# A change to a kernel

A Trainium2 kernel in raw Bass. Each change is traced through the code before it is run; then its result is given, and at the end why.

## The inputs

From the reference program:

~~~python
kernel_name = 'mk_flamingo_gated_d1_seqx_r8_1c1614'
~~~

The reference program's inputs, by name, type and shape:

~~~text
x: float32 [64, 128, 128]
ctx_512: float32 [64, 77, 64]
g_xattn: float32 [1]
g_ffn: float32 [1]
L0_xattn_Wq: float32 [128, 128]
L0_xattn_bq: float32 [128]
L0_xattn_Wk: float32 [64, 128]
L0_xattn_bk: float32 [128]
L0_xattn_Wv: float32 [64, 128]
L0_xattn_bv: float32 [128]
L0_xattn_Wo: float32 [128, 128]
L0_xattn_bo: float32 [128]
L0_ffn_Wg: float32 [128, 8]
L0_ffn_bg: float32 [8]
L0_ffn_W1: float32 [8, 128, 512]
L0_ffn_b1: float32 [8, 512]
L0_ffn_W2: float32 [8, 512, 128]
L0_ffn_b2: float32 [8, 128]
~~~

## The kernel

This version passes the check below. Parts that the changes do not touch are left out, as marked.

~~~python
from contextlib import ExitStack
import concourse.bass as bass
from concourse import mybir
F32 = mybir.dt.float32
F32R = mybir.dt.float32r
BF16 = mybir.dt.bfloat16
I32 = mybir.dt.int32
ALU = mybir.AluOpType
ACT = mybir.ActivationFunctionType
AX = mybir.AxisListType
HEADS = 16
DK = 8
EPS = 1e-5
HI = 64
LK = 78
# ... lines 16 to 18 left out
def flamingo(nc, x, ctx_in, g_xattn, g_ffn, Wq, bq, Wk, bk, Wv, bv, Wo, bo, Wg, bg, W1, b1, W2, b2, out):
    B, T, D = x.shape
    KV, DC = ctx_in.shape[1:]
    CB = 4
    QUADS = B // CB
    XB = 8
    LOADS = B // XB
    HALF = HEADS // 2
    RK = KV - HI
    RR = HALF * RK
    CH = 4
    PAIR = 2 * DK
    CT = 2 * PAIR
    SCALE = float(1.0 / (DK ** 0.5))
    E, _, F = W1.shape
    FC = F // 128
    TILE = 256
    SUB = TILE // 128
    TILES = 2 * B * T // TILE + E
# ... lines 38 to 43 stand in the diff
    O_W2 = F + FC
    O_B2 = O_W2 + FC * D
    BUNDLE = O_B2 + D
# ... lines 47 to 54 stand in the diff
            return es.enter_context(nc.psum_tensor(name, shape, dt))
        def sem(name):
            return es.enter_context(nc.semaphore(name))
        ident = sb("ident", [128, 128])
# ... lines 59 to 66 left out
        gate = sb("gate", [128, 2])
# ... lines 68 to 97 left out
        rank_e = sb("rank_e", [T, E])
        ones = sb("ones", [T, T], BF16)
        before = sb("before", [T, T], BF16)
# ... lines 101 to 105 left out
        top = sb("top", [T, B, 2])
        onehot = sb("onehot", [T, XB, 2, E])
        chosen = sb("chosen", [T, XB + 1, E], BF16)
        weight = sb("weight", [T, B, 2])
        row_stat = sb("row_stat", [T, B])
        base = sb("base", [T, E])
        region = sb("region", [T, E])
        place = sb("place", [T, XB, E])
        slot_f = sb("slot_f", [T, XB, 2])
        labels = sb("labels", [T, XB, 2, 2], I32)
# ... lines 116 to 140 stand in the diff
                size *= d
            view = space[:, start:start + size]
            if len(dims) == 2:
                return view.rearrange("p (a b) -> p a b", b=dims[1])
# ... lines 145 to 157 stand in the diff
        xgT = late_keys[:, 4 * F:4 * F + 2 * TILE].rearrange("p (u s) -> p u s", u=2)
        xgT_low = late_keys[:, 4 * F + 2 * TILE:4 * F + 4 * TILE].rearrange("p (u s) -> p u s", u=2)
        s_ps = ps("s_ps", [T, 4, 512])
        pair_ps = ps("pair_ps", [128, 2, 512])
        av_ps = ps("av_ps", [T, 512])
# ... lines 163 to 168 stand in the diff
        kv_weights_in = sem("kv_weights_in")
# ... lines 170 to 188 left out
        turn_sb = sem("turn_sb")
# ... lines 190 to 192 left out
        s_done = sem("s_done")
        max_done = sem("max_done")
        less_done = sem("less_done")
        exp_done = sem("exp_done")
        ptA_ps = sem("ptA_ps")
        ptB_ps = sem("ptB_ps")
        ptA_sb = sem("ptA_sb")
        ptB_sb = sem("ptB_sb")
        av_done = sem("av_done")
# ... lines 202 to 204 left out
        cc_done = sem("cc_done")
        xbo_done = sem("xbo_done")
        x2_done = sem("x2_done")
        logit_done = sem("logit_done")
# ... lines 209 to 216 left out
        chain = sem("chain")
        pool_passed = sem("pool_passed")
# ... lines 219 to 223 left out
        route = sem("route")
# ... lines 225 to 230 stand in the diff
        scattered = [sem(f"scattered{u}") for u in range(ROWS_DEEP)]
        xg_in = [sem(f"xg_in{u}") for u in range(2)]
# ... lines 233 to 236 left out
        xgT_ps = sem("xgT_ps")
        xgT_high = sem("xgT_high")
        xgT_sb = sem("xgT_sb")
        h_ps = sem("h_ps")
# ... lines 241 to 247 stand in the diff
        res_chain = sem("res_chain")
        res_done = sem("res_done")
# ... lines 250 to 257 stand in the diff
        KM_IN = 16 * HEADS
        def steps(eng, step):
            for k in range(FIRST, START * XB):
                step(k, k % XB, k // XB)
# ... lines 262 to 268 stand in the diff
        def has_turn(k):
            return has(k, 0) or has(k, 3) or has(k, 5)
        def group(u, turn):
            return turn - 1 if u >= 5 else turn - 2
# ... lines 273 to 280 left out
        def quad(k, u, turn):
            late_half = u // CB
            return turn * 2 + (1 + late_half), turn + late_half, u % CB
        def has_quad(k):
            return not isinstance(k, int) or 0 <= k // CB + 1 < QUADS
# ... lines 286 to 299 stand in the diff
        def _(sp):
            def load_ctx(c, u):
                if c >= 2:
                    sp.wait_ge(ctxT_ps, c - 1)
                src = ctx_in[c * CB:(c + 1) * CB]
                sp.dma_start(ctx_rows[:, u, :, 0:DC], src.rearrange("b p d -> p b d")).then_inc(ctx_rows_in[u], 16)
# ... lines 306 to 337 left out
            for c in range(QUADS):
# ... lines 339 to 341 left out
                    load_ctx(c + 2, c % 2)
# ... lines 343 to 375 stand in the diff
                sp.dma_start(picked[:, u], expert_out[bass.ds(c * (RB * T * 2), RB * T * 2), :].rearrange(
# ... lines 377 to 383 left out
        def _(pool):
            made = [0]
            def make(instruction):
                made[0] += 1
                instruction.then_inc(const_made, 1)
                pool.wait_ge(const_made, made[0])
# ... lines 390 to 397 left out
            def routing_consts(k):
                if k == 0:
                    make(nc.gpsimd.memset(ones[:, :], 1.0))
                    make(nc.gpsimd.affine_select(out=before[:, :], in_=ones[:, :], compare_op=ALU.is_gt, fill=0.0,
                                                 base=0, pattern=[[1, T]], channel_multiplier=-1))
# ... lines 403 to 422 stand in the diff
                    pool.wait_ge(var_done, k + 2)
                    if isinstance(k, int) and k == -1:
                        pool.wait_ge(masks_made, 4)
                    nc.gpsimd.sem_inc(pool_passed)
# ... lines 427 to 450 left out
                if has(k, 21):
# ... lines 452 to 455 left out
                    nc.gpsimd.sem_inc(pool_passed)
                    for c in range(2):
                        nc.gpsimd.indirect_dma_start(
                            out=routed, out_offset=bass.IndirectOffsetOnAxis(
                                ap=nrow[:, d, c, D + 1:D + 2].bitcast(I32), axis=0),
                            in_=nrow[:, d, c, 0:D + 1], in_offset=None).then_inc(scattered[d], 16)
# ... lines 462 to 477 stand in the diff
            act.dma_start(wk[DC:DC + 1, :], bk.rearrange("(a n) -> a n", a=1)).then_inc(kv_weights_in, 16)
# ... lines 479 to 483 left out
            act.dma_start(gate[:, 0:1], g_xattn.partition_broadcast(128)).then_inc(gates_done, 16)
            act.dma_start(gate[:, 1:2], g_ffn.partition_broadcast(128)).then_inc(gates_done, 16)
# ... lines 486 to 572 left out
            def tile_step(k, u):
                if has_tile(k, 0):
                    act.wait_ge(xgT_ps, k + 1)
                    if has_tile(k, 2):
                        act.wait_ge(h_ps, k - 1)
                    nc.scalar.activation(xgT[:, u, :], misc_ps[:, 0:TILE], ACT.Copy).then_inc(xgT_high, 1)
                if has_tile(k, 1):
                    v = 1 - u
                    act.wait_ge(h_ps, k)
                    act.wait_ge(w2_done, k)
                    if has_tile(k, 3):
                        act.wait_ge(y_ps, k - 2)
# ... lines 585 to 591 stand in the diff
                              xs[:, bass.ds(i * RB, RB), :]).then_inc(res_out, 16)
            act.wait_ge(res_out, 16 * (B // RB))
        @block.vector
        def _(dve):
# ... lines 596 to 608 left out
            nc.vector.tensor_copy(
                v_rest[:, :, :, :, :].rearrange("p u b x (c s d) -> p (u b x) c s d", s=2, d=PAIR)[:, :, :, 1],
                restmask[:, :].rearrange("p (c d) -> p c d", d=PAIR).unsqueeze(1).broadcast_to(
                    [RR, 2 * CB * 2, CH, PAIR])).then_inc(masks_made, 1)
# ... lines 613 to 618 stand in the diff
                    dve.wait_ge(s_done, 2 * b + (x + 1))
                    at(dve, less_done, 2 * b + (x - 1))
                    nc.vector.tensor_reduce(
                        mx[:, x, :],
                        s_ps[:, 2 * x:2 * x + 2, 0:CH * LK].rearrange("q t (r k) -> q t r k", k=LK)[:, :, :, 0:KV],
                        AX.X, ALU.max).then_inc(max_done, 1)
# ... lines 625 to 682 left out
                def routing_end(g):
# ... lines 684 to 704 left out
                    if u == 3:
                        dve.wait_ge(route, first + 21)
                        nc.vector.tensor_reduce(slot_f[:, :, :], onehot[:, :, :, :], AX.X, ALU.add).then_inc(route, 1)
                    if u == 4:
# ... lines 709 to 711 left out
                        nc.vector.tensor_copy(labels[:, :, :, 0], result_row[:, bass.ds(g * XB, XB), :]).then_inc(route, 1)
                def places(g):
# ... lines 714 to 723 stand in the diff
                if has(k, 2):
# ... lines 725 to 817 left out
                if has(k, 20):
                    g, j, d, uses = row_of(u, turn, 20)
# ... lines 820 to 825 stand in the diff
                    low = w1_low[:, e * F:(e + 1) * F]
                    nc.vector.tensor_tensor(low.bitcast(F32R), low, experts[:, e, 0:F], ALU.subtract).then_inc(w1_split, 1)
                if has_quad(k):
                    c, _, phase = quad(k, u, turn)
                    if phase == 0:
                        dve.wait_ge(ctxT_sb, c + 1)
                        at(dve, v_rest_ps, c)
                        rows = ctxT[:, :].rearrange("p (b k) -> p b k", b=CB)
                        nc.vector.tensor_copy(
                            ctx_pairs[:, :, :].rearrange("p b (i k) -> p b i k", i=2),
                            rows[:, :, 0:HI].unsqueeze(2).broadcast_to([DC + 1, CB, 2, HI])).then_inc(copies_done, 1)
# ... lines 837 to 925 stand in the diff
                    dve.wait_ge(picked_in[u], i * 16 + 16)
# ... lines 927 to 936 left out
        def _(pe):
# ... lines 938 to 944 left out
            def quad_read(k, u, turn):
# ... lines 946 to 950 left out
                if phase == 2:
                    pe.wait_ge(v_even_done, c + 1)
# ... lines 953 to 958 stand in the diff
# ... lines 959 to 961 left out
                    pe.wait_ge(km_in[half], (turn if u == 0 else turn + 1) * KM_IN)
# ... lines 963 to 965 left out
                    for n, (qpart, kpart) in enumerate(((0, 0), (1, 0), (0, 1))):
                        for t in range(4):
                            rows = slice(32 * t, 32 * t + 32)
                            last = nc.tensor.matmul(s_ps[:, t, 0:CH * LK], qst[rows, v, qpart, :],
                                                    km[rows, half, kpart, j].rearrange("p r k -> p (r k)"),
# ... lines 971 to 982 stand in the diff
# ... lines 983 to 1016 left out
                if has_quad(k):
# ... lines 1018 to 1041 left out
                    if phase == 3:
# ... lines 1043 to 1047 left out
                        last.then_inc(v_rest_ps, 1)
                if has(k, 1):
# ... lines 1050 to 1056 stand in the diff
                if has_turn(k):
                    if has(k, 2):
                        pe.wait_ge(ptB_sb, 2 * k - 2)
# ... lines 1060 to 1073 left out
                if has_turn(k):
                    if has_quad(k):
                        quad_read(k, u, turn)
# ... lines 1077 to 1082 stand in the diff
                        last = nc.tensor.matmul(misc_ps[:, 0:T], wq[:, :], tT[:, 0:T], start=True, stop=True)
                    if has(k, 3):
                        last = nc.tensor.matmul(misc_ps[:, T:2 * T], tT[:, T:2 * T], wo[:, :], start=True, stop=True)
                    if has(k, 5):
                        if isinstance(k, int) and k == 5:
# ... lines 1088 to 1093 stand in the diff
                if has(k, 2):
# ... lines 1095 to 1097 left out
                    last.then_inc(back_ps, 1)
# ... lines 1099 to 1103 left out
            def tile_step(k, u):
                if has_tile(k, 0):
                    pe.wait_ge(xg_in[u], (k // 2) * 16 + 16 if isinstance(k, int) else (k - u) * 8 + 16)
# ... lines 1107 to 1112 stand in the diff
                    pe.wait_ge(xgT_sb, k)
                    pe.wait_ge(w1_done, 2 * k)
                    if has_tile(k, 3):
                        pe.wait_ge(h_sb, (k - 2) * FC)
                    for c in range(FC):
                        dst = st_ps[:, v, c // 2, (c % 2) * TILE:(c % 2 + 1) * TILE]
                        high = w1_now[:, v, c * 128:(c + 1) * 128]
                        low = w1_low_now[:, v, c * 128:(c + 1) * 128]
                        nc.tensor.matmul(dst, high, xgT[:, v, :], start=True, stop=False)
                        nc.tensor.matmul(dst, low, xgT[:, v, :], start=False, stop=False)
                        last = nc.tensor.matmul(dst, high, xgT_low[:, v, :], start=False, stop=True)
                    last.then_inc(h_ps, 1)
                if has_tile(k, 2):
                    pe.wait_ge(h_sb, (k - 1) * FC)
                    pe.wait_ge(w2_done, k - 1)
                    if has_tile(k, 4):
                        pe.wait_ge(y_done, k - 3)
                    for s_ in range(SUB):
                        for c in range(FC):
                            last = nc.tensor.matmul(pair_ps[:, u, s_ * D:(s_ + 1) * D],
                                                    hT[:, u, c, s_ * 128:(s_ + 1) * 128],
# ... lines 1134 to 1141 stand in the diff
def kernel(**inputs):
# ... lines 1143 to 1156 left out
~~~

## The check

Each version is built for the chip and then run in the instruction-level simulator with its race detector on. The run must end, and the outputs must be finite and agree with the reference within bounds. A version can fail by a data race, a semaphore race, a deadlock, NaN or inf, wrong values, a read of memory that it has not written, or a refusal by the build. The simulator fills memory that was never written with NaN and refuses most reads of bytes that still belong to an earlier tile. The race detector takes semaphore waits and drains, with what follows from them, as order. Queue order serves between TensorE's matmuls and transposes, except in the row-tile case below; on another engine it does not order a compute instruction's write after an earlier compute instruction's read, whatever the distance. It also counts as data races, when nothing orders them, two engines on one PSUM bank and 32-partition quadrant, reads included; two matmuls from different row tiles of one tiling mode into one bank and quadrant; and two Pool instructions in which different Q7 cores both read or both write the same 16 partitions, the cores being counted from each operand's start partition. A wait on an engine's compute instruction covers its earlier compute instructions. Most reads of SBUF or PSUM bytes last written under another tensor's name are refused, padding included.

## Change 1, to the kernel above

~~~diff
--- before.py
+++ after.py
@@ -38,6 +38,9 @@
     ROWS_DEEP = 8
     REGION = B * T + TILE
     ROUTE = 26
+    Y_DEEP = 8
+    EARLY = 40
+    EARLY_GROUPS = 6
     RB = 4
     PICKS = 4
     O_B1 = F
@@ -47,8 +50,8 @@
     NORMS = B + 8
     es = ExitStack()
     with es:
-        routed = nc.dram_tensor("routed", (E * REGION + 2 * TILE, D + 1), F32, kind="Internal").ap()
-        expert_out = nc.dram_tensor("expert_out", (2 * B * T + 2 * TILE, D), F32, kind="Internal").ap()
+        routed = nc.dram_tensor("routed", (E * REGION + E * TILE, D + 1), F32, kind="Internal").ap()
+        expert_out = nc.dram_tensor("expert_out", (2 * B * T + 2 * E * TILE, D), F32, kind="Internal").ap()
         def sb(name, shape, dt=F32):
             return es.enter_context(nc.sbuf_tensor(name, shape, dt))
         def ps(name, shape, dt=F32):
@@ -116,25 +119,28 @@
         scale_now = sb("scale_now", [T, XB])
         shift_now = sb("shift_now", [T, XB])
         nrow = sb("nrow", [T, ROWS_DEEP, 2, D + 2])
-        ntile = sb("ntile", [T, E])
-        ntile_i = sb("ntile_i", [T, E], I32)
-        cum = sb("cum", [T, 2, E])
-        first_row = sb("first_row", [T, E])
-        row_step = sb("row_step", [1, E - 1])
+        tiles_f = sb("tiles_f", [T, E])
+        tiles_i = sb("tiles_i", [T, E], I32)
+        whole = sb("whole", [T, E])
+        up_to = sb("up_to", [T, E, E])
+        up_to_tiles = sb("up_to_tiles", [T, E, E])
+        cum = sb("cum", [T, 2 * E])
+        rest_first = sb("rest_first", [T, E])
+        first_row = sb("first_row", [T, 2 * E + 1])
+        row_step = sb("row_step", [T, 2 * E])
+        expert_step = sb("expert_step", [T, 2 * E])
+        reached = sb("reached", [T, 2 * E])
+        reached_by = sb("reached_by", [T, 2 * E])
+        tile_no = sb("tile_no", [T, 1])
+        tile_rows = sb("tile_rows", [T, 1])
+        tile_f = sb("tile_f", [T, 2])
+        tile_table = sb("tile_table", [1, 2, 2, TILES], I32)
         fill_row = sb("fill_row", [1, E], I32)
-        tile_no = sb("tile_no", [1, TILES])
-        spare = sb("spare", [1, TILES])
-        reached = sb("reached", [1, TILES, E])
-        row_steps = sb("row_steps", [1, TILES, E - 1])
-        row_f = sb("row_f", [1, TILES])
-        spare_by = sb("spare_by", [1, TILES])
-        tile_f = sb("tile_f", [1, TILES])
-        tile_row = sb("tile_row", [1, TILES], I32)
-        tile_expert = sb("tile_expert", [1, TILES], I32)
-        empty = sb("empty", [128, 2, SUB, D + 1])
+        empty = sb("empty", [128, SUB, D])
+        empty_label = sb("empty_label", [128, 2 * E, SUB], I32)
         result_row = sb("result_row", [T, B, 2], I32)
         row_first = sb("row_first", [128, 2, SUB], I32)
-        row_now = sb("row_now", [128, 2, SUB], I32)
+        row_now = sb("row_now", [128, Y_DEEP, SUB], I32)
         def part(space, start, *dims):
             size = 1
             for d in dims:
@@ -145,13 +151,13 @@
             return view.rearrange("p (a b c) -> p a b c", b=dims[1], c=dims[2])
         O_XG = max(2 * BUNDLE + 2 * FC * TILE, PICKS * RB * 2 * D)
         O_YB = O_XG + 2 * SUB * (D + 1)
-        late = sb("late", [128, O_YB + 2 * SUB * D])
+        late = sb("late", [128, O_YB + Y_DEEP * SUB * D])
         v_pairs = late[:, 0:2 * CB * HALF * CT].rearrange("p (u b j c) -> p u b j c", u=2, b=CB, j=HALF)
         wbuf = part(late, 0, 2, BUNDLE)
         hT = part(late, 2 * BUNDLE, 2, FC, TILE)
         picked = part(late, 0, PICKS, RB, 2 * D)
         xg = part(late, O_XG, 2, SUB, D + 1)
-        yb = part(late, O_YB, 2, SUB, D)
+        yb = part(late, O_YB, Y_DEEP, SUB, D)
         late_keys = km[:, :, :, :, :, :].rearrange("p u t b r k -> p (u t b r k)")
         w1_now = late_keys[:, 0:2 * F].rearrange("p (u f) -> p u f", u=2)
         w1_low_now = late_keys[:, 2 * F:4 * F].rearrange("p (u f) -> p u f", u=2)
@@ -163,6 +169,8 @@
         misc_ps = ps("misc_ps", [128, 512])
         turned_rows = pair_ps[:, 1, T:4 * T]
         count_ps = s_ps[:, 2, CH * LK + 8:CH * LK + 8 + (XB + 1) * E]
+        last_count_ps = av_ps[:, 0:(XB + 1) * E]
+        table_ps = [misc_ps[0:1, 2 * T + 16:2 * T + 16 + 2 * TILES], av_ps[0:1, T:T + 2 * TILES]]
         st_ps = s_ps[:, :, :].rearrange("p (v c) n -> p v c n", v=2)
         const_made = sem("const_made")
         masks_made = sem("masks_made")
@@ -225,6 +233,7 @@
         count_done = sem("count_done")
         fill_known = sem("fill_known")
         filled = sem("filled")
+        tile_columns = sem("tile_columns")
         table_done = sem("table_done")
         row_x = sem("row_x")
         row_label = sem("row_label")
@@ -241,7 +250,7 @@
         h_sb = sem("h_sb")
         y_ps = sem("y_ps")
         y_done = sem("y_done")
-        y_out = [sem(f"y_out{u}") for u in range(2)]
+        y_out = [sem(f"y_out{u}") for u in range(Y_DEEP)]
         row_first_done = sem("row_first_done")
         row_now_done = sem("row_now_done")
         picked_in = [sem(f"picked_in{u}") for u in range(PICKS)]
@@ -250,8 +259,9 @@
         res_out = sem("res_out")
         block = es.enter_context(nc.Block())
         FIRST = -CB
-        LAST_STEP = B + 21
-        ALL_CONSTS = 15
+        LATE = B + 5
+        LATE_STEPS = 16
+        ALL_CONSTS = 19
         SPLIT = 16
         START = 4
         TURNS = B // XB - 1 - START
@@ -262,7 +272,7 @@
             with eng.Fori(0, TURNS) as i:
                 for u in range(XB):
                     step(i * XB + (START * XB + u), u, i + START)
-            for k in range(B - XB, LAST_STEP):
+            for k in range(B - XB, LATE):
                 step(k, k % XB, k // XB)
         def has(k, lag):
             return not isinstance(k, int) or 0 <= k - lag < B
@@ -286,14 +296,15 @@
         def half_of(u, lag):
             b = (u - lag) % XB
             return (b // CB) % 2, b % CB
-        def tile_steps(eng, step):
-            for k in range(4):
-                step(k, k % 2)
-            with eng.Fori(0, (TILES - 4) // 2) as i:
-                for u in range(2):
-                    step(i * 2 + (4 + u), u)
-            for k in range(TILES, TILES + 2):
-                step(k, k % 2)
+        def tile_steps(eng, step, tile_step, body):
+            for t in range(LATE_STEPS):
+                step(LATE + t, (LATE + t) % XB, (LATE + t) // XB)
+                tile_step(t, t % body)
+            with eng.Fori(0, (TILES - LATE_STEPS) // body) as i:
+                for u in range(body):
+                    tile_step(i * body + (LATE_STEPS + u), u)
+            for t in range(TILES, TILES + 2):
+                tile_step(t, t % body)
         def has_tile(k, lag):
             return not isinstance(k, int) or 0 <= k - lag < TILES
         @block.sync
@@ -343,33 +354,42 @@
                 mask_keys(c, c % 2)
                 if c in (2, 3, 5, 7):
                     load_experts((2, 3, 5, 7).index(c))
+            def load_tile(table, i, u):
+                idx = tile_table[0:1, table, 0, i:i + 1] if isinstance(i, int) else tile_table[0:1, table, 0, bass.ds(i, 1)]
+                row = sp.value_load(idx, min_val=0, max_val=E * REGION + (E - 1) * TILE)
+                if not isinstance(i, int) or i >= 2:
+                    sp.wait_ge(xgT_ps, i - 1)
+                    sp.wait_ge(row_first_done, i - 1)
+                sp.dma_start(xg[:, u], routed[bass.ds(row, TILE), :].rearrange("(p s) d -> p s d", s=SUB)).then_inc(xg_in[u], 16)
+            def fill(row, n):
+                rows = routed[bass.ds(row, TILE), :].rearrange("(p s) d -> p s d", s=SUB)
+                sp.dma_start(rows[:, :, 0:D], empty[:, :, :]).then_inc(filled, 16)
+                with nc.allow_non_contiguous_dma("one place per row"):
+                    sp.dma_start(rows[:, :, D:D + 1], empty_label[:, n, :].bitcast(F32).unsqueeze(2)).then_inc(filled, 16)
             sp.wait_ge(const_made, ALL_CONSTS)
-            for u in range(2):
-                sp.dma_start(routed[E * REGION + u * TILE:E * REGION + (u + 1) * TILE, :].rearrange(
-                    "(p s) d -> p s d", s=SUB), empty[:, u]).then_inc(filled, 16)
+            for n in range(E):
+                fill(E * REGION + n * TILE, E + n)
+            sp.wait_ge(table_done, 1)
+            for u in range(ROWS_DEEP):
+                sp.wait_ge(scattered[u], 32 * EARLY_GROUPS)
+            for i in range(LATE_STEPS):
+                load_tile(0, i, i % 2)
             sp.wait_ge(fill_known, 1)
             for e in range(E):
                 row = sp.value_load(fill_row[0:1, e:e + 1], min_val=0, max_val=E * REGION - TILE)
-                sp.dma_start(routed[bass.ds(row, TILE), :].rearrange("(p s) d -> p s d", s=SUB),
-                             empty[:, e % 2]).then_inc(filled, 16)
-            sp.wait_ge(filled, 16 * (E + 2))
-            sp.wait_ge(table_done, 1)
+                fill(row, e)
+            with sp.Fori(0, (EARLY - LATE_STEPS) // 2) as i:
+                for u in range(2):
+                    load_tile(0, i * 2 + (u + LATE_STEPS), u)
+            sp.wait_ge(filled, 16 * 4 * E)
+            sp.wait_ge(table_done, 2)
             for u in range(ROWS_DEEP):
                 sp.wait_ge(scattered[u], 32 * (B // ROWS_DEEP))
-            def load_tile(i, u):
-                row = sp.value_load(tile_row[0:1, i:i + 1] if isinstance(i, int) else tile_row[0:1, bass.ds(i, 1)],
-                                    min_val=0, max_val=E * REGION + TILE)
-                if not isinstance(i, int):
-                    sp.wait_ge(xgT_ps, i - 1)
-                    sp.wait_ge(row_first_done, i - 1)
-                sp.dma_start(xg[:, u], routed[bass.ds(row, TILE), :].rearrange("(p s) d -> p s d", s=SUB)).then_inc(xg_in[u], 16)
-            for u in range(2):
-                load_tile(u, u)
-            with sp.Fori(0, TILES // 2 - 1) as i:
+            with sp.Fori(0, (TILES - EARLY) // 2) as i:
                 for u in range(2):
-                    load_tile(i * 2 + (u + 2), u)
-            for u in range(2):
-                sp.wait_ge(y_out[u], 16 * SUB * (TILES // 2))
+                    load_tile(1, i * 2 + (u + EARLY), u)
+            for u in range(Y_DEEP):
+                sp.wait_ge(y_out[u], 16 * SUB * (TILES // Y_DEEP))
             def load_picked(c, u):
                 if not isinstance(c, int):
                     sp.wait_ge(res_done, (c - (PICKS - 1)) * RB)
@@ -403,20 +423,25 @@
                 if k == 1:
                     make(nc.gpsimd.iota(rank_e[:, :], pattern=[[-1, E]], base=E, channel_multiplier=0,
                                         allow_small_or_imprecise_dtypes=True))
-                    make(nc.gpsimd.iota(tile_no[:, :], pattern=[[1, TILES]], base=0, channel_multiplier=0,
+                    make(nc.gpsimd.iota(tile_no[:, :], pattern=[[0, 1]], base=0, channel_multiplier=1,
                                         allow_small_or_imprecise_dtypes=True))
+                    make(nc.gpsimd.iota(tile_rows[:, :], pattern=[[0, 1]], base=0, channel_multiplier=TILE,
+                                        allow_small_or_imprecise_dtypes=True))
+                    make(nc.gpsimd.iota(first_row[:, 2 * E:2 * E + 1], pattern=[[0, 1]], base=E * REGION - 2 * B * T,
+                                        channel_multiplier=0, allow_small_or_imprecise_dtypes=True))
+                    make(nc.gpsimd.memset(expert_step[:, :], 1.0))
+                    make(nc.gpsimd.memset(expert_step[:, E - 1:E], 1.0 - E))
+                    make(nc.gpsimd.memset(expert_step[:, 2 * E - 1:2 * E], 0.0))
                     make(nc.gpsimd.iota(base[:, :], pattern=[[REGION, E]], base=0, channel_multiplier=0,
                                         allow_small_or_imprecise_dtypes=True))
                     make(nc.gpsimd.iota(region[:, :], pattern=[[REGION, E]], base=0, channel_multiplier=0,
                                         allow_small_or_imprecise_dtypes=True))
-                    make(nc.gpsimd.iota(spare[:, :], pattern=[[0, TILES // 2], [TILE, 2]], base=E * REGION,
-                                        channel_multiplier=0, allow_small_or_imprecise_dtypes=True))
                 if k == 2:
                     make(nc.gpsimd.iota(result_row[:, :, :], pattern=[[2 * T, B], [1, 2]], base=0,
                                         channel_multiplier=2))
-                    make(nc.gpsimd.memset(empty[:, :, :, :], 0.0))
+                    make(nc.gpsimd.memset(empty[:, :, :], 0.0))
                 if k == 3:
-                    make(nc.gpsimd.iota(empty[:, :, :, D].bitcast(I32), pattern=[[TILE, 2], [1, SUB]],
+                    make(nc.gpsimd.iota(empty_label[:, :, :], pattern=[[TILE, 2 * E], [1, SUB]],
                                         base=2 * B * T, channel_multiplier=SUB))
             def step(k, u, turn):
                 if has_norm(k):
@@ -462,16 +487,23 @@
                 if isinstance(k, int):
                     routing_consts(k)
             steps(pool, step)
-            with pool.Fori(0, TILES // 2) as i:
-                for u in range(2):
-                    k = i * 2 + u
-                    pool.wait_ge(row_now_done, k + 1)
-                    pool.wait_ge(y_done, k + 1)
-                    nc.gpsimd.sem_inc(pool_passed)
-                    for s_ in range(SUB):
-                        nc.gpsimd.indirect_dma_start(
-                            out=expert_out, out_offset=bass.IndirectOffsetOnAxis(ap=row_now[:, u, s_:s_ + 1], axis=0),
-                            in_=yb[:, u, s_, :], in_offset=None).then_inc(y_out[u], 16)
+            def results(k, u):
+                pool.wait_ge(row_now_done, k + 1)
+                pool.wait_ge(y_done, k + 1)
+                nc.gpsimd.sem_inc(pool_passed)
+                for s_ in range(SUB):
+                    nc.gpsimd.indirect_dma_start(
+                        out=expert_out, out_offset=bass.IndirectOffsetOnAxis(ap=row_now[:, u, s_:s_ + 1], axis=0),
+                        in_=yb[:, u, s_, :], in_offset=None).then_inc(y_out[u], 16)
+            for t in range(LATE_STEPS):
+                step(LATE + t, (LATE + t) % XB, (LATE + t) // XB)
+                if t >= 3:
+                    results(t - 3, (t - 3) % Y_DEEP)
+            for t in range(LATE_STEPS - 3, LATE_STEPS):
+                results(t, t % Y_DEEP)
+            with pool.Fori(0, (TILES - LATE_STEPS) // Y_DEEP) as i:
+                for u in range(Y_DEEP):
+                    results(i * Y_DEEP + (LATE_STEPS + u), u)
         @block.scalar
         def _(act):
             act.dma_start(wk[0:DC, :], Wk).then_inc(kv_weights_in, 16)
@@ -585,7 +617,8 @@
                     for c in range(FC):
                         nc.scalar.activation(hT[:, v, c, :], st_ps[:, v, c // 2, (c % 2) * TILE:(c % 2 + 1) * TILE],
                                              ACT.Gelu_apprx_tanh, bias=wbuf[:, v, O_B1 + c:O_B1 + c + 1]).then_inc(h_sb, 1)
-            tile_steps(act, tile_step)
+            act.wait_ge(s_done, 2 * B)
+            tile_steps(act, step, tile_step, 2)
             with act.Fori(0, B // RB) as i:
                 act.wait_ge(res_done, i * RB + RB)
                 act.dma_start(out[bass.ds(i * RB, RB)].rearrange("b p d -> p b d"),
@@ -613,6 +646,47 @@
             for half in range(2):
                 nc.vector.memset(km[:, half, :, :, :, :].bitcast(F32), 0.0).then_inc(masks_made, 1)
             nc.vector.memset(chosen[:, XB, :], 0.0).then_inc(masks_made, 1)
+            made = [0]
+            def link(instruction):
+                made[0] += 1
+                instruction.then_inc(chain, 1)
+                dve.wait_ge(chain, made[0])
+            def early_table(n):
+                early = cum[:, 0:E]
+                early_first = first_row[:, 0:E]
+                if n == 0:
+                    dve.wait_ge(route, (EARLY_GROUPS - 1) * ROUTE + 20)
+                    link(nc.vector.tensor_tensor(tiles_f[:, :], base[:, :], region[:, :], ALU.subtract))
+                    link(nc.vector.tensor_copy(tiles_i[:, :], tiles_f[:, :]))
+                    link(nc.vector.tensor_scalar(tiles_i[:, :], tiles_i[:, :], TILE.bit_length() - 1, None,
+                                                 ALU.arith_shift_right))
+                    link(nc.vector.tensor_tensor(up_to[:, :, :], rank_e[:, :].unsqueeze(1).broadcast_to([T, E, E]),
+                                                 rank_e[:, :].unsqueeze(2).broadcast_to([T, E, E]), ALU.is_ge))
+                if n == 1:
+                    link(nc.vector.tensor_copy(whole[:, :], tiles_i[:, :]))
+                    link(nc.vector.tensor_tensor(up_to_tiles[:, :, :], up_to[:, :, :],
+                                                 whole[:, :].unsqueeze(1).broadcast_to([T, E, E]), ALU.mult))
+                    link(nc.vector.tensor_reduce(early, up_to_tiles[:, :, :], AX.X, ALU.add))
+                if n == 2:
+                    link(nc.vector.tensor_tensor(early_first, early, whole[:, :], ALU.subtract))
+                    link(nc.vector.scalar_tensor_tensor(out=early_first, in0=early_first, scalar=-float(TILE),
+                                                        in1=region[:, :], op0=ALU.mult, op1=ALU.add))
+                    link(nc.vector.scalar_tensor_tensor(out=rest_first[:, :], in0=whole[:, :], scalar=float(TILE),
+                                                        in1=region[:, :], op0=ALU.mult, op1=ALU.add))
+                if n == 3:
+                    link(nc.vector.tensor_tensor(row_step[:, 0:E - 1], first_row[:, 1:E], first_row[:, 0:E - 1],
+                                                 ALU.subtract))
+                    link(nc.vector.tensor_scalar(reached[:, 0:E - 1], cum[:, 0:E - 1], tile_no[:, 0:1], None, ALU.is_le))
+                    link(nc.vector.tensor_tensor(reached_by[:, 0:E - 1], reached[:, 0:E - 1], row_step[:, 0:E - 1],
+                                                 ALU.mult))
+                if n == 4:
+                    link(nc.vector.tensor_reduce(tile_f[:, 0:1], reached_by[:, 0:E - 1], AX.X, ALU.add))
+                    link(nc.vector.tensor_tensor(tile_f[:, 0:1], tile_f[:, 0:1], tile_rows[:, :], ALU.add))
+                    nc.vector.tensor_reduce(tile_f[:, 1:2], reached[:, 0:E - 1], AX.X, ALU.add).then_inc(tile_columns, 1)
+                if n == 6:
+                    nc.vector.tensor_copy(tile_table[:, 0, :, :], table_ps[0].rearrange("p (a n) -> p a n", a=2)
+                                          ).then_inc(table_done, 1)
+                    dve.wait_ge(table_done, 1)
             def step(k, u, turn):
                 def maxima(x):
                     b = k - 1
@@ -714,10 +788,11 @@
                     first = g * ROUTE
                     dve.wait_ge(count_done, g + 1)
                     dve.wait_ge(route, first + 18)
-                    nc.vector.tensor_tensor(place[:, :, :], count_ps[:, 0:XB * E].rearrange("p (b e) -> p b e", e=E),
+                    now_ps = last_count_ps if k >= LATE else count_ps
+                    nc.vector.tensor_tensor(place[:, :, :], now_ps[:, 0:XB * E].rearrange("p (b e) -> p b e", e=E),
                                             base[:, :].unsqueeze(1).broadcast_to([T, XB, E]), ALU.add).then_inc(route, 1)
                     dve.wait_ge(route, first + 19)
-                    nc.vector.tensor_tensor(base[:, :], count_ps[:, XB * E:(XB + 1) * E], base[:, :],
+                    nc.vector.tensor_tensor(base[:, :], now_ps[:, XB * E:(XB + 1) * E], base[:, :],
                                             ALU.add).then_inc(route, 1)
                 if has(k, 1):
                     maxima(0)
@@ -820,6 +895,8 @@
                     dve.wait_ge(route, g * ROUTE + ROUTE)
                     at(dve, scattered[d], uses * 32)
                     nc.vector.tensor_copy(nrow[:, d, :, D:D + 2].bitcast(I32), labels[:, j, :, :]).then_inc(row_label, 1)
+                if EARLY_GROUPS * XB + 12 <= k < EARLY_GROUPS * XB + 19:
+                    early_table(k - EARLY_GROUPS * XB - 12)
                 if SPLIT < k <= SPLIT + E:
                     e = k - SPLIT - 1
                     dve.wait_ge(w1_high, e + 1)
@@ -837,89 +914,96 @@
                         nc.vector.tensor_copy(
                             ctx_rest[:, :, :].rearrange("p b (h k) -> p b h k", h=HALF),
                             rows[:, :, HI:KV].unsqueeze(2).broadcast_to([DC + 1, CB, HALF, RK])).then_inc(copies_done, 1)
-            for k in range(FIRST, LAST_STEP):
+            for k in range(FIRST, LATE):
                 step(k, k % XB, k // XB)
-            made = [0]
-            def link(instruction):
-                made[0] += 1
-                instruction.then_inc(chain, 1)
-                dve.wait_ge(chain, made[0])
-            dve.wait_ge(route, B // XB * ROUTE)
-            nc.vector.tensor_copy(fill_row[:, :], base[0:1, :]).then_inc(fill_known, 1)
-            link(nc.vector.scalar_tensor_tensor(out=ntile[:, :], in0=base[:, :], scalar=float(TILE - 1), in1=region[:, :],
-                                                op0=ALU.add, op1=ALU.subtract))
-            link(nc.vector.tensor_copy(ntile_i[:, :], ntile[:, :]))
-            link(nc.vector.tensor_scalar(ntile_i[:, :], ntile_i[:, :], TILE.bit_length() - 1, None,
-                                         ALU.arith_shift_right))
-            link(nc.vector.tensor_copy(ntile[:, :], ntile_i[:, :]))
-            link(nc.vector.tensor_copy(cum[:, 0, :], ntile[:, :]))
-            c = 0
-            step_ = 1
-            while step_ < E:
-                nc.vector.tensor_copy(cum[:, 1 - c, 0:step_], cum[:, c, 0:step_]).then_inc(chain, 1)
-                made[0] += 1
-                link(nc.vector.tensor_tensor(cum[:, 1 - c, step_:E], cum[:, c, step_:E], cum[:, c, 0:E - step_],
-                                             ALU.add))
-                c = 1 - c
-                step_ *= 2
-            link(nc.vector.tensor_tensor(first_row[:, :], cum[:, c, :], ntile[:, :], ALU.subtract))
-            link(nc.vector.scalar_tensor_tensor(out=first_row[:, :], in0=first_row[:, :], scalar=-float(TILE),
-                                                in1=region[:, :], op0=ALU.mult, op1=ALU.add))
-            link(nc.vector.tensor_tensor(row_step[:, :], first_row[0:1, 1:E], first_row[0:1, 0:E - 1], ALU.subtract))
-            link(nc.vector.tensor_tensor(reached[:, :, :],
-                                         tile_no[:, :].unsqueeze(2).broadcast_to([1, TILES, E]),
-                                         cum[0:1, c, :].unsqueeze(1).broadcast_to([1, TILES, E]), ALU.is_ge))
-            link(nc.vector.tensor_tensor(row_steps[:, :, :], reached[:, :, 0:E - 1],
-                                         row_step[:, :].unsqueeze(1).broadcast_to([1, TILES, E - 1]), ALU.mult))
-            link(nc.vector.tensor_reduce(row_f[:, :], row_steps[:, :, :], AX.X, ALU.add))
-            link(nc.vector.scalar_tensor_tensor(out=row_f[:, :], in0=tile_no[:, :], scalar=float(TILE), in1=row_f[:, :],
-                                                op0=ALU.mult, op1=ALU.add))
-            link(nc.vector.tensor_scalar(row_f[:, :], row_f[:, :], first_row[0:1, 0:1], None, ALU.add))
-            link(nc.vector.tensor_tensor(spare_by[:, :], spare[:, :], row_f[:, :], ALU.subtract))
-            link(nc.vector.tensor_tensor(spare_by[:, :], spare_by[:, :], reached[:, :, E - 1], ALU.mult))
-            link(nc.vector.tensor_tensor(row_f[:, :], row_f[:, :], spare_by[:, :], ALU.add))
-            link(nc.vector.tensor_copy(tile_row[:, :], row_f[:, :]))
-            link(nc.vector.tensor_reduce(tile_f[:, :], reached[:, :, 0:E - 1], AX.X, ALU.add))
-            nc.vector.tensor_copy(tile_expert[:, :], tile_f[:, :]).then_inc(table_done, 1)
-            link(nc.vector.tensor_tensor(row_stat[:, :], top[:, :, 0], top[:, :, 1], ALU.add))
-            link(nc.vector.tensor_scalar(row_stat[:, :], row_stat[:, :], 1e-8, None, ALU.add))
-            link(nc.vector.reciprocal(row_stat[:, :], row_stat[:, :]))
-            link(nc.vector.tensor_tensor(weight[:, :, :], top[:, :, 0:2],
-                                         row_stat[:, :].unsqueeze(2).broadcast_to([T, B, 2]), ALU.mult))
-            link(nc.vector.tensor_scalar(weight[:, :, :], weight[:, :, :], gate[:, 1:2], None, ALU.mult))
-            dve.wait_ge(table_done, 1)
+            def late_table(t):
+                late = cum[:, E:2 * E]
+                late_first = first_row[:, E:2 * E]
+                if t == 6:
+                    dve.wait_ge(route, B // XB * ROUTE - 6)
+                    nc.vector.tensor_copy(fill_row[:, :], base[0:1, :]).then_inc(fill_known, 1)
+                    link(nc.vector.scalar_tensor_tensor(out=tiles_f[:, :], in0=base[:, :], scalar=float(TILE - 1),
+                                                        in1=region[:, :], op0=ALU.add, op1=ALU.subtract))
+                    link(nc.vector.tensor_copy(tiles_i[:, :], tiles_f[:, :]))
+                if t == 7:
+                    link(nc.vector.tensor_scalar(tiles_i[:, :], tiles_i[:, :], TILE.bit_length() - 1, None,
+                                                 ALU.arith_shift_right))
+                    link(nc.vector.tensor_copy(tiles_f[:, :], tiles_i[:, :]))
+                if t == 8:
+                    link(nc.vector.tensor_tensor(tiles_f[:, :], tiles_f[:, :], whole[:, :], ALU.subtract))
+                    link(nc.vector.tensor_tensor(up_to_tiles[:, :, :], up_to[:, :, :],
+                                                 tiles_f[:, :].unsqueeze(1).broadcast_to([T, E, E]), ALU.mult))
+                if t == 9:
+                    link(nc.vector.tensor_reduce(late, up_to_tiles[:, :, :], AX.X, ALU.add))
+                    link(nc.vector.tensor_scalar(late, late, cum[:, E - 1:E], None, ALU.add))
+                if t == 10:
+                    link(nc.vector.tensor_tensor(late_first, late, tiles_f[:, :], ALU.subtract))
+                    link(nc.vector.scalar_tensor_tensor(out=late_first, in0=late_first, scalar=-float(TILE),
+                                                        in1=rest_first[:, :], op0=ALU.mult, op1=ALU.add))
+                if t == 11:
+                    link(nc.vector.tensor_tensor(row_step[:, :], first_row[:, 1:2 * E + 1], first_row[:, 0:2 * E],
+                                                 ALU.subtract))
+                    link(nc.vector.tensor_scalar(reached[:, :], cum[:, :], tile_no[:, 0:1], None, ALU.is_le))
+                if t == 12:
+                    link(nc.vector.tensor_tensor(reached_by[:, :], reached[:, :], row_step[:, :], ALU.mult))
+                    link(nc.vector.tensor_reduce(tile_f[:, 0:1], reached_by[:, :], AX.X, ALU.add))
+                    link(nc.vector.tensor_tensor(tile_f[:, 0:1], tile_f[:, 0:1], tile_rows[:, :], ALU.add))
+                if t == 13:
+                    link(nc.vector.tensor_tensor(reached_by[:, :], reached[:, :], expert_step[:, :], ALU.mult))
+                    nc.vector.tensor_reduce(tile_f[:, 1:2], reached_by[:, :], AX.X, ALU.add).then_inc(tile_columns, 1)
+                if t == 14:
+                    link(nc.vector.tensor_tensor(row_stat[:, :], top[:, :, 0], top[:, :, 1], ALU.add))
+                    link(nc.vector.tensor_scalar(row_stat[:, :], row_stat[:, :], 1e-8, None, ALU.add))
+                    link(nc.vector.reciprocal(row_stat[:, :], row_stat[:, :]))
+                if t == 15:
+                    link(nc.vector.tensor_tensor(weight[:, :, :], top[:, :, 0:2],
+                                                 row_stat[:, :].unsqueeze(2).broadcast_to([T, B, 2]), ALU.mult))
+                    link(nc.vector.tensor_scalar(weight[:, :, :], weight[:, :, :], gate[:, 1:2], None, ALU.mult))
+                    dve.wait_ge(xgT_ps, t + 1)
+                    nc.vector.tensor_copy(tile_table[:, 1, :, :], table_ps[1].rearrange("p (a n) -> p a n", a=2)
+                                          ).then_inc(table_done, 1)
+                    dve.wait_ge(table_done, 2)
+            dve.wait_ge(s_done, 2 * B)
+            dve.wait_ge(av_done, 2 * B)
             dve.wait_ge(experts_in, 16 * (1 + 2 * FC))
             dve.wait_ge(w1_split, E)
             def tile_step(k, u):
                 if has_tile(k, 0):
-                    idx = tile_expert[0:1, k:k + 1] if isinstance(k, int) else tile_expert[0:1, bass.ds(k, 1)]
+                    v = u % 2
+                    idx = tile_table[0:1, 0, 1, k:k + 1] if isinstance(k, int) else tile_table[0:1, 1, 1, bass.ds(k, 1)]
                     e = dve.value_load(idx, min_val=0, max_val=E - 1)
                     if has_tile(k, 2):
                         dve.wait_ge(h_ps, k - 1)
-                    nc.vector.tensor_copy(w1_now[:, u, :],
+                    nc.vector.tensor_copy(w1_now[:, v, :],
                                           arena[:, bass.ds(e * BUNDLE, F)].bitcast(F32R)).then_inc(w1_done, 1)
-                    nc.vector.tensor_copy(w1_low_now[:, u, :],
+                    nc.vector.tensor_copy(w1_low_now[:, v, :],
                                           arena[:, bass.ds(e * F + E * BUNDLE, F)].bitcast(F32R)).then_inc(w1_done, 1)
                     dve.wait_ge(xgT_high, k + 1)
-                    nc.vector.tensor_tensor(xgT_low[:, u, :], misc_ps[:, 0:TILE], xgT[:, u, :].bitcast(F32),
+                    nc.vector.tensor_tensor(xgT_low[:, v, :], misc_ps[:, 0:TILE], xgT[:, v, :].bitcast(F32),
                                             ALU.subtract).then_inc(xgT_sb, 1)
                 if has_tile(k, 2):
-                    if has_tile(k, 4):
-                        dve.wait_ge(y_out[u], (k - u) * 8 * SUB - 16 * SUB)
+                    v = u % 2
+                    w = (u - 2) % Y_DEEP
+                    if has_tile(k, 2 + Y_DEEP):
+                        uses = (k - 2) // Y_DEEP * 16 * SUB if isinstance(k, int) else (
+                            (k - u) * (16 * SUB // Y_DEEP) if u >= 2 else (k - u) * (16 * SUB // Y_DEEP) - 16 * SUB)
+                        dve.wait_ge(y_out[w], uses)
                     dve.wait_ge(row_first_done, k - 1)
-                    nc.vector.tensor_copy(row_now[:, u, :], row_first[:, u, :]).then_inc(row_now_done, 1)
+                    nc.vector.tensor_copy(row_now[:, w, :], row_first[:, v, :]).then_inc(row_now_done, 1)
                     dve.wait_ge(y_ps, k - 1)
-                    nc.vector.tensor_tensor(yb[:, u], pair_ps[:, u, 0:TILE].rearrange("p (s d) -> p s d", s=SUB),
-                                            wbuf[:, u, O_B2:BUNDLE].unsqueeze(1).broadcast_to([128, SUB, D]), ALU.add).then_inc(y_done, 1)
+                    nc.vector.tensor_tensor(yb[:, w], pair_ps[:, v, 0:TILE].rearrange("p (s d) -> p s d", s=SUB),
+                                            wbuf[:, v, O_B2:BUNDLE].unsqueeze(1).broadcast_to([128, SUB, D]), ALU.add).then_inc(y_done, 1)
                 if has_tile(k, 0):
                     if has_tile(k, 2):
                         dve.wait_ge(row_now_done, k - 1)
-                    nc.vector.tensor_copy(row_first[:, u, :], xg[:, u, :, D].bitcast(I32)).then_inc(row_first_done, 1)
+                    nc.vector.tensor_copy(row_first[:, v, :], xg[:, v, :, D].bitcast(I32)).then_inc(row_first_done, 1)
                     if has_tile(k, 2):
                         dve.wait_ge(y_done, k - 1)
-                    nc.vector.tensor_copy(wbuf[:, u, F:BUNDLE],
+                    nc.vector.tensor_copy(wbuf[:, v, F:BUNDLE],
                                           arena[:, bass.ds(e * BUNDLE + F, BUNDLE - F)]).then_inc(w2_done, 1)
-            tile_steps(dve, tile_step)
+                if isinstance(k, int):
+                    late_table(k)
+            tile_steps(dve, step, tile_step, Y_DEEP)
             with dve.Fori(0, B // RB // PICKS) as i:
                 for u in range(PICKS):
                     c = i * PICKS + u
@@ -953,6 +1037,12 @@
                     pe.wait_ge(v_odd_done, c + 1)
                 if phase == 3:
                     pe.wait_ge(v_rest_done, c + 1)
+            def turn_table(n):
+                pe.wait_ge(tile_columns, n + 1)
+                for a in range(2):
+                    last = nc.tensor.transpose(table_ps[n][:, a * TILES:(a + 1) * TILES], tile_f[0:TILES, a:a + 1],
+                                               ident[0:TILES, 0:TILES])
+                return last
             def step(k, u, turn):
                 def scores():
                     b = k - 1
@@ -971,12 +1061,12 @@
                                                     start=(n == 0), stop=(n == 2))
                             if n == 2 and t % 2 == 1:
                                 last.then_inc(s_done, 1)
-                def counts(g):
+                def counts(g, now_ps=count_ps):
                     pe.wait_ge(route, g * ROUTE + 17)
-                    nc.tensor.matmul(count_ps, before[:, :], chosen[:, :, :].rearrange("p b e -> p (b e)"),
+                    nc.tensor.matmul(now_ps, before[:, :], chosen[:, :, :].rearrange("p b e -> p (b e)"),
                                      start=True, stop=False, skip_group_check=True)
                     for j in range(XB):
-                        last = nc.tensor.matmul(count_ps[:, (j + 1) * E:], ones[:, :],
+                        last = nc.tensor.matmul(now_ps[:, (j + 1) * E:], ones[:, :],
                                                 chosen[:, j, :].unsqueeze(1).broadcast_to([T, XB - j, E]),
                                                 start=False, stop=True, skip_group_check=True)
                     last.then_inc(count_done, 1)
@@ -1050,7 +1140,7 @@
                     scores()
                 elif has_group(k, u) and u == 3:
                     pe.wait_ge(exp_done, 2 * B)
-                    counts(group(u, turn))
+                    counts(group(u, turn), last_count_ps if k >= LATE else count_ps)
                 if has(k, 2):
                     turn_weights(k - 2, 1)
                     weighted(0)
@@ -1077,6 +1167,8 @@
                     else:
                         projections_read(k - 1)
                     pe.wait_ge(turn_sb, k + 1)
+                    if isinstance(k, int) and k == EARLY_GROUPS * XB + 19:
+                        pe.wait_ge(table_done, 1)
                     if has(k, 0):
                         if isinstance(k, int) and k == 0:
                             pe.wait_ge(q_weights_in, 32)
@@ -1088,6 +1180,8 @@
                             pe.wait_ge(wg_in, 32)
                         last = nc.tensor.matmul(misc_ps[:, 2 * T:2 * T + E], tT[:, 2 * T:3 * T], wg[:, :],
                                                 start=True, stop=True)
+                    if isinstance(k, int) and k == EARLY_GROUPS * XB + 18:
+                        last = turn_table(0)
                     last.then_inc(proj_ps, 1)
                 if has(k, 1):
                     less_maxima(1)
@@ -1107,6 +1201,8 @@
                     at(pe, xgT_sb, k)
                     for s_ in range(SUB):
                         last = nc.tensor.transpose(misc_ps[:, s_ * 128:(s_ + 1) * 128], xg[:, u, s_, 0:D], ident[:, :])
+                    if isinstance(k, int) and k == LATE_STEPS - 1:
+                        last = turn_table(1)
                     last.then_inc(xgT_ps, 1)
                 if has_tile(k, 1):
                     v = 1 - u
@@ -1134,8 +1230,14 @@
                                                     wbuf[:, u, O_W2 + c * D:O_W2 + (c + 1) * D],
                                                     start=(c == 0), stop=(c == FC - 1))
                     last.then_inc(y_ps, 1)
-            pe.wait_ge(table_done, 1)
-            tile_steps(pe, tile_step)
+            pe.wait_ge(logit_done, B)
+            pe.wait_ge(turn_sb, B + 5)
+            pe.wait_ge(exp_done, 2 * B)
+            pe.wait_ge(ptA_sb, 2 * B)
+            pe.wait_ge(ptB_sb, 2 * B)
+            pe.wait_ge(cc_done, B)
+            pe.wait_ge(route, (B // XB - 2) * ROUTE + 20)
+            tile_steps(pe, step, tile_step, 2)
 _INS = ['x', 'ctx_512', 'g_xattn', 'g_ffn', 'L0_xattn_Wq', 'L0_xattn_bq', 'L0_xattn_Wk', 'L0_xattn_bk', 'L0_xattn_Wv',
         'L0_xattn_bv', 'L0_xattn_Wo', 'L0_xattn_bo', 'L0_ffn_Wg', 'L0_ffn_bg', 'L0_ffn_W1', 'L0_ffn_b1', 'L0_ffn_W2',
         'L0_ffn_b2']
~~~

### Trace

1. Hunks in order.
- Constants: `Y_DEEP = 8`, `EARLY = 40`, `EARLY_GROUPS = 6`; `routed` and `expert_out` get longer tails.
- SBUF: `[1, TILES]` scratch gives way to `[T, ...]` columns (`cum`, `first_row`, `tile_f`), plus `tile_table`, `empty_label`, and deeper `row_now` and `yb`.
- PSUM: `last_count_ps` in `av_ps`; `table_ps` in `misc_ps` and `av_ps`.
- Semaphores: `tile_columns`, eight `y_out`; `ALL_CONSTS` 19.
- Loops: the last 16 steps interleave with tiles 0-15.
- SP: fills and loads in two phases.
- Pool: constants, `results`.
- ACT: waits on `s_done`.
- DVE: `early_table`, `late_table`, the 8-slot ring.
- PE: `turn_table`, a `counts` target, waits before the tiles.

2. Sizes. The slices fit T = D = 128. The loop constants fit B = 64 and E = 8, giving TILES = 72. `table_ps[0]` is columns 272 to 416 of 512; `table_ps[1]` is 128 to 272. `last_count_ps` takes 72 columns. (72-16)/8 = 7, (72-40)/2 = 16 and (40-16)/2 = 12 are whole. SBUF gains 6144 bytes for `yb` and about 2 KiB of small tiles; `reached`, `row_steps`, the row scratch and half of `empty` give back about 7 KiB. Growth is small.

3. Constants count. At k == 1, `tile_rows`, one `first_row` column and three `expert_step` memsets are added and `spare` goes: 15+5-1 = 19. All are made before `base`, on one semaphore with a wait after each, so a wait that covers `base` covers them. DVE's own constant wait is in left-out lines. `expert_step`'s overlapping memsets are separated by `make`'s waits.

4. Can 40 tiles be trusted after six groups? Six groups route 6*8*128*2 = 12288 rows, or 48 tiles. Eight experts each lose less than one tile to rounding, so at least 41 are whole. Tiles 0-39 are therefore complete.

5. Early arithmetic. `up_to[e,j]` is E-j >= E-e, that is j <= e, so `early` is an inclusive sum. `early_first` is region - 256*(early - whole); adding `tile_rows` gives the row. `first_row[0]` is 0, so summing the steps needs no extra term.

6. Late arithmetic. `late_first` starts from `rest_first` = region + 256*whole. The last `first_row` column is E*REGION - 16384; a spare tile p >= 64 lands at E*REGION + 256*(p-64), at most 7 spares up, which is `max_val`. Total tiles are never below 64. `expert_step` sums 0..7, subtracts 7 at the early end, then 0..7 again, last step 0. Entries 0-39 of table 1 equal those of table 0, so DVE reading table 1 for tile 16 onwards agrees with SP's table 0 loads.

7. Is `base` the right snapshot? At k = 60 `early_table(0)` waits `route` for 5*26+20. PE's `counts` sits at u == 3, group turn-2: group 5 at k = 59, group 6 at 67. `routing_end` at u == 3 already needs first+21, so `places` is no later than that step. The snapshot at 60 comes before group 6's update, and `link` waits for the read. `late_table` at t = 6 is k = 75, group 7, waiting 202 = 7*26+20. Neither wait is short or beyond reach.

8. Table 0 in PSUM. DVE n = 4 (k = 64) increments `tile_columns` after the linked first column; PE at k = 66 waits for 1, transposes `tile_f[0:72]`, and `proj_ps` is incremented by the last transpose. Has DVE waited for that increment before n = 6 reads? Batch 63's output product is also in k = 66 (`has(k, 3)`), and its reader's wait lies in lines 725-817, left out. Nothing printed shows a read before it. PE's next `misc_ps` writes, at 67, wait `table_done`. Whether ACT reads that bank then is also left out.

9. Table 1. PE at t = 15 waits `tile_columns` 2, set at t = 13, after DVE's `places` read of `av_ps` at t = 6. DVE waits `xgT_ps` 16, incremented on the final transpose, before reading. `cc_done` B precedes the use of `av_ps` for counts. These transposes put fp32 into fp32 PSUM, whole numbers below 2^24. PE's earlier read of `tile_f` is finished before t = 12 rewrites it, once n = 6 has the table.

10. Does `count_ps` collide with `st_ps`? Both are `s_ps`. Group 6's last read raises `route` to 6*26+20; PE waits exactly `(B // XB - 2) * ROUTE + 20`. Group 7 at k = 75 >= LATE uses `av_ps` on both engines. The `elif` in PE needs no score step, so only integer k of 65 or more reaches `k >= LATE`. Softmax readers are covered by `exp_done`, turned tiles by `ptA_sb`, `ptB_sb` and `turn_sb`, and `misc_ps` by `logit_done`.

11. SBUF aliasing. `v_pairs` ends at 2048; `xg` starts at 4096 or beyond, so SP's earlier loads miss it. `wbuf` is written after `av_done` 2B, and `km` is reused after `s_done` 2B on both ACT and DVE.

12. The DRAM races. SP waits `scattered[u]` for 32*6, which DVE's slot reuse makes complete for batches 0-47; batch 47 goes out at k = 68, before LATE. Later scatters land at or after the early counts, so they miss whole tiles. The fills start at the final `base` and extend 256 rows, inside REGION's slack. `filled` counts 4 per expert, 16*4*E. Labels of `empty_label` run to 2BT+16*256, the new tail, each once. Rows get columns 0:D and D from two DMAs, both counted before table 1 loads.

13. `y_out` ring. k = 10: tile 8, slot 0, uses 1*32. k = 16, u = 0: tile 14, slot 6, 64-32 = 32. k = 18, u = 2: tile 16, slot 0, 64. k = 73: tile 71, slot 7, 256. All match the earlier uses. Pool's `results` use t % 8, the same slot; the final wait is 32*9 = 288. `v = u % 2` keeps `wbuf` and `row_first` parity.

14. Deadlock? At t Pool handles tile t-3, which DVE finishes in its tile step t-1. DVE's tile 10 wants tile 0's output, issued at Pool's t = 3. PE's y of tile t-2 needs ACT's gelu of the previous tile; no wait looks forward. SP's load 15 needs 14 transposes, `fill_known` comes at t = 6, and table 1 needs only tile 15's transpose, loaded before. No cycle closes.

15. Build. There are more unrolled `value_load`s: 28 on SP, 24 on DVE. The Trainium skill does not say how many registers a sequencer has. Operands start at partition 0; Pool touches no PSUM.

16. Weighing: no fault is certain in the printed lines. The riskiest new access is DVE's read of `table_ps[0]` in `misc_ps`; the rewrite is closed by `pe.wait_ge(table_done, 1)` at k = 67, while the wait on the write is in left-out code. Register pressure and a bank conflict there are the remaining doubts. The forecast is a pass.

Verdict before the run: it passes the check (chance of passing: 72 in 100).

### Result

The version passed the check. It also gave the right result on a Trainium2 chip.

## Why change 1 passed

A near version failed with a data race:

~~~text
RaceCondition: Single-core race (core 0)
WRITE(expert_out) without proper synchronization with prior op WRITE(expert_out) that updates y_out6 to 192, but this WRITE only waited on y_out6 >= 160. Both are SDMA packets (numbered per (queue, engine) ring, over the whole run, in the order their producers registered them): prior is packet #221 on SWDGE queue 0 (qPoolDynamic) engine 14; current is packet #232 on SWDGE queue 0 (qPoolDynamic) engine 8: different SDMA engines of one queue, and nothing but a waited semaphore orders packets across engines. Remedy: wait the earlier DMA's semaphore before issuing the later one, or keep every pack [cut]
[cut]
~~~

From that version to this one:

~~~diff
--- before.py
+++ after.py
@@ -51,6 +51,6 @@
     es = ExitStack()
     with es:
-        routed = nc.dram_tensor("routed", (E * REGION + TILE, D + 1), F32, kind="Internal").ap()
-        expert_out = nc.dram_tensor("expert_out", (2 * B * T + 2 * TILE, D), F32, kind="Internal").ap()
+        routed = nc.dram_tensor("routed", (E * REGION + E * TILE, D + 1), F32, kind="Internal").ap()
+        expert_out = nc.dram_tensor("expert_out", (2 * B * T + 2 * E * TILE, D), F32, kind="Internal").ap()
         def sb(name, shape, dt=F32):
             return es.enter_context(nc.sbuf_tensor(name, shape, dt))
@@ -137,5 +137,6 @@
         tile_table = sb("tile_table", [1, 2, 2, TILES], I32)
         fill_row = sb("fill_row", [1, E], I32)
-        empty = sb("empty", [128, 2, SUB, D + 1])
+        empty = sb("empty", [128, SUB, D])
+        empty_label = sb("empty_label", [128, 2 * E, SUB], I32)
         result_row = sb("result_row", [T, B, 2], I32)
         row_first = sb("row_first", [128, 2, SUB], I32)
@@ -356,12 +357,17 @@
             def load_tile(table, i, u):
                 idx = tile_table[0:1, table, 0, i:i + 1] if isinstance(i, int) else tile_table[0:1, table, 0, bass.ds(i, 1)]
-                row = sp.value_load(idx, min_val=0, max_val=E * REGION)
+                row = sp.value_load(idx, min_val=0, max_val=E * REGION + (E - 1) * TILE)
                 if not isinstance(i, int) or i >= 2:
                     sp.wait_ge(xgT_ps, i - 1)
                     sp.wait_ge(row_first_done, i - 1)
                 sp.dma_start(xg[:, u], routed[bass.ds(row, TILE), :].rearrange("(p s) d -> p s d", s=SUB)).then_inc(xg_in[u], 16)
+            def fill(row, n):
+                rows = routed[bass.ds(row, TILE), :].rearrange("(p s) d -> p s d", s=SUB)
+                sp.dma_start(rows[:, :, 0:D], empty[:, :, :]).then_inc(filled, 16)
+                with nc.allow_non_contiguous_dma("one place per row"):
+                    sp.dma_start(rows[:, :, D:D + 1], empty_label[:, n, :].bitcast(F32).unsqueeze(2)).then_inc(filled, 16)
             sp.wait_ge(const_made, ALL_CONSTS)
-            sp.dma_start(routed[E * REGION:E * REGION + TILE, :].rearrange("(p s) d -> p s d", s=SUB),
-                         empty[:, 0]).then_inc(filled, 16)
+            for n in range(E):
+                fill(E * REGION + n * TILE, E + n)
             sp.wait_ge(table_done, 1)
             for u in range(ROWS_DEEP):
@@ -372,10 +378,9 @@
             for e in range(E):
                 row = sp.value_load(fill_row[0:1, e:e + 1], min_val=0, max_val=E * REGION - TILE)
-                sp.dma_start(routed[bass.ds(row, TILE), :].rearrange("(p s) d -> p s d", s=SUB),
-                             empty[:, e % 2]).then_inc(filled, 16)
+                fill(row, e)
             with sp.Fori(0, (EARLY - LATE_STEPS) // 2) as i:
                 for u in range(2):
                     load_tile(0, i * 2 + (u + LATE_STEPS), u)
-            sp.wait_ge(filled, 16 * (E + 1))
+            sp.wait_ge(filled, 16 * 4 * E)
             sp.wait_ge(table_done, 2)
             for u in range(ROWS_DEEP):
@@ -423,6 +428,6 @@
                     make(nc.gpsimd.iota(tile_rows[:, :], pattern=[[0, 1]], base=0, channel_multiplier=TILE,
                                         allow_small_or_imprecise_dtypes=True))
-                    make(nc.gpsimd.iota(first_row[:, 2 * E:2 * E + 1], pattern=[[0, 1]], base=E * REGION,
-                                        channel_multiplier=-TILE, allow_small_or_imprecise_dtypes=True))
+                    make(nc.gpsimd.iota(first_row[:, 2 * E:2 * E + 1], pattern=[[0, 1]], base=E * REGION - 2 * B * T,
+                                        channel_multiplier=0, allow_small_or_imprecise_dtypes=True))
                     make(nc.gpsimd.memset(expert_step[:, :], 1.0))
                     make(nc.gpsimd.memset(expert_step[:, E - 1:E], 1.0 - E))
@@ -435,7 +440,7 @@
                     make(nc.gpsimd.iota(result_row[:, :, :], pattern=[[2 * T, B], [1, 2]], base=0,
                                         channel_multiplier=2))
-                    make(nc.gpsimd.memset(empty[:, :, :, :], 0.0))
+                    make(nc.gpsimd.memset(empty[:, :, :], 0.0))
                 if k == 3:
-                    make(nc.gpsimd.iota(empty[:, :, :, D].bitcast(I32), pattern=[[TILE, 2], [1, SUB]],
+                    make(nc.gpsimd.iota(empty_label[:, :, :], pattern=[[TILE, 2 * E], [1, SUB]],
                                         base=2 * B * T, channel_multiplier=SUB))
             def step(k, u, turn):
~~~

The easiest place to break was `expert_out`. Up to eight result tiles are in flight, and each `y_out` slot orders only its own reuse, so tiles in different slots must scatter to different rows. The line that keeps this is `empty_label`'s iota, `pattern=[[TILE, 2 * E], [1, SUB]]`: sixteen label blocks of 256 rows. `fill(row, e)` takes block e, and the spare tiles take blocks E to 2E-1. `first_row`'s last column, E*REGION - 16384, gives each spare tile its own `routed` rows.

The near version had two label blocks. `empty[:, e % 2]` gave experts of equal parity the same padding rows, and `channel_multiplier=-TILE` sent every spare tile to the one block at E*REGION, labelled from `empty[:, 0]`.

In the message, y_out6 at 192 is the sixth use of slot 6, tile 46; the wait for 160 is the one DVE made before filling that slot. The current write is therefore likely tile 47 to 53, carrying the same labels as tile 46; the message does not name the tiles or the rows. The deciding rule, that only a waited semaphore orders packets across engines, stands in the message and in the Trainium skill's DMA page.

The trace in hindsight. Step 12 decided it, only in passing: "Labels of `empty_label` run to 2BT+16*256, the new tail, each once" closes the `expert_out` risk, though it is not tied to the eight slots in flight. Step 6's distinct spare rows complete it. Step 16 ranked another access as riskiest.

Step 14 is false at "DVE's tile 10 wants tile 0's output": tile step 10 fills slot 0 for tile 8. It is also false at "ACT's gelu of the previous tile": PE's y of tile t-2 waits `h_sb` for (t-1)*FC, the gelu of tile t-2 itself, which ACT makes in its tile step t-1. The conclusion stands. The other recounted numbers agree: 41 whole tiles, 202, 176, 512, 288.

Steps 3, 7, 8 and 10 leaned partly on left-out lines. The pass settles, for the check, step 8's doubt over `proj_ps` and bank sharing, and step 15's over registers; the chip run gave the right result.

To carry over. When a change deepens the ring of output buffers behind indirect scatters, check that all tiles now in flight, padding and spare tiles included, name different destination rows, since a per-slot semaphore, waited on before that slot's reuse, does not order the tiles still in flight in the other slots.
